# A change to a kernel

A Trainium2 kernel in raw Bass. Each change is traced through the code before it is run; then its result is given, and at the end why.

## The inputs

From the reference program:

~~~python
kernel_name = 'mk_perceiver_d2_seqx_r8_9b854c'
~~~

The reference program's inputs, by name, type and shape:

~~~text
x: float32 [128, 32, 128]
ctx_1024: float32 [128, 257, 128]
mask_1x1xSxS2_fk0: float32 [1, 1, 32, 257]
mask_BxS2_bk0: bool [128, 257]
L0_attn_w_qkv: float32 [128, 3072]
L0_attn_w_out: float32 [1024, 128]
L0_attn_b_out: float32 [128]
L0_ffn_ln1_weight: float32 [128]
L0_ffn_ln1_bias: float32 [128]
L0_ffn_ln2_weight: float32 [128]
L0_ffn_ln2_bias: float32 [128]
L0_ffn_qkv_weight: float32 [192, 128]
L0_ffn_proj_weight: float32 [128, 128]
L0_ffn_router_weight: float32 [128, 8]
L0_ffn_moe_w1: float32 [8, 128, 256]
L0_ffn_moe_w2: float32 [8, 256, 128]
L1_xattn_Wq: float32 [128, 128]
L1_xattn_Wk: float32 [128, 128]
L1_xattn_Wv: float32 [128, 128]
L1_xattn_Wo: float32 [128, 128]
L1_attn_norm_w: float32 [128]
L1_attn_Wq: float32 [128, 1024]
L1_attn_Wkv: float32 [128, 1024]
L1_attn_Wout: float32 [512, 128]
L1_attn_q_gamma: float32 [16, 64]
L1_attn_k_gamma: float32 [8, 64]
L1_ffn_w1s: float32 [128, 512]
L1_ffn_w2s: float32 [128, 512]
L1_ffn_w3s: float32 [512, 128]
L1_ffn_W1: float32 [8, 128, 512]
L1_ffn_W2: float32 [8, 128, 512]
L1_ffn_W3: float32 [8, 512, 128]
L1_ffn_Wg: float32 [128, 8]
~~~

## The kernel

This version passes the check below. Parts that the changes do not touch are left out, as marked.

~~~python
from contextlib import ExitStack
import numpy as np
import concourse.bass as bass
from concourse import mybir
ALU = mybir.AluOpType
ACT = mybir.ActivationFunctionType
F32 = mybir.dt.float32
U8 = mybir.dt.uint8
U32 = mybir.dt.uint32
AX = mybir.AxisListType.X
P = 128
B, S, D = 128, 32, 128
NT = B * S // P
BT = P // S
# ... lines 15 to 19 left out
ST = NT + 8
# ... lines 21 to 23 left out
def steps(eng, n, body, ways=2):
# ... lines 25 to 31 left out
def wait(eng, sem, value):
    if isinstance(value, int) and value <= 0:
        return
    eng.wait_ge(sem, value)
def wait_apart(eng, sem, value):
    wait(eng, sem, value)
    if not isinstance(value, int):
        eng.wait_ge(sem, 1)
def ts(t, w):
    return bass.ds(t * w, w)
# ... lines 42 to 44 left out
        def _(sp):
            for s in sems:
                sp.sem_clear(s)
class Core:
    def __init__(self, nc, ctx):
        self.semaphore = lambda name: ctx.enter_context(nc.semaphore(name))
def warm_up(pe, k, bank, n):
    for _ in range(n):
# ... lines 53 to 63 left out
        block = ctx.enter_context(nc.Block())
# ... lines 65 to 96 left out
        block = ctx.enter_context(nc.Block())
        @block.sync
        def _(sp):
            sp.dma_start(k.X[:, :, :], x.rearrange("(t b) s h -> (b s) t h", b=BT)).then_inc(xl, 16)
            for dst, src in consts:
                sp.dma_start(dst, src).then_inc(cl, 16)
            sp.wait_ge(cl, 16 * len(consts))
# ... lines 104 to 113 left out
        def sb(name, shape, dt=F32):
            return ctx.enter_context(nc.sbuf_tensor("glu_" + name, shape, dt))
        sems = []
        def sem(name):
            sems.append(ctx.enter_context(nc.semaphore("glu_" + name)))
            return sems[-1]
        WAYS = 4
# ... lines 121 to 123 left out
        xT = [sb(f"xT{i}", [P, P]) for i in range(2)]
        ge = [sb(f"gelu{i}", [P, JZ]) for i in range(2)]
        gh = [sb(f"gh{i}", [P, JZ]) for i in range(2)]
        gT = [sb(f"gh_T{i}", [JC, NJ * P]) for i in range(2)]
        pX, pG, pY, pH = k.bank[0], k.bank[5], k.bank[6], k.bank[7]
        pC = k.bank[1:5]
        landed = [sem(f"ctx_landed{i}") for i in range(WAYS)]
        normed = sem("x_normed")
        turned = sem("x_transposed")
        xt_ready = sem("xT_copied")
# ... lines 134 to 138 left out
        g_turned = sem("gh_transposed")
        gt_ready = sem("gh_T_copied")
        y_ready = sem("y_ready")
        added = sem("residual_chain")
        next_loaded = sem("next_weights_loaded")
        ctx.callback(clear_semaphores, nc, sems)
        block = ctx.enter_context(nc.Block())
        @block.sync
        def _(sp):
            def load(t, slot):
                sp.dma_start(cN[slot][:, :, :, :], ctxN[t]).then_inc(landed[slot], 16)
# ... lines 150 to 172 left out
            def transpose(t, slot):
                pe.wait_ge(normed, t + 1)
                wait(pe, xt_ready, t)
                pe.transpose(pX[:, 0:P], xn[slot % 2][:, :], k.ident[:, :]).then_inc(turned, 1)
# ... lines 177 to 239 left out
            def g_copy(t, slot):
                act.wait_ge(g_turned, t + 1)
                wait(act, y_ready, t - 1)
                act.activation(gT[slot % 2][:, :], pG[0:JC, 0:NJ * P], ACT.Copy).then_inc(gt_ready, 1)
# ... lines 244 to 270 left out
            def gate(t, slot):
                dve.wait_ge(ge_ready, t + 1)
                wait(dve, g_turned, t - 1)
                dve.tensor_tensor(gh[slot % 2][:, :], ge[slot % 2][:, :], pH[:, 0:JZ], ALU.mult).then_inc(gh_ready, 1)
            def add(t, slot):
                dve.wait_ge(y_ready, t + 1)
                residual_tile(dve, k, t, pY[:, 0:D], added, 2 * t)
# ... lines 278 to 296 left out
def spread(ap, n):
    return ap.unsqueeze(2).broadcast_to([ap.shape[0], ap.shape[1], n])
# ... lines 299 to 305 left out
        def sb(name, shape, dt=F32):
            return ctx.enter_context(nc.sbuf_tensor("lin_" + name, shape, dt))
        sems = []
        def sem(name):
            sems.append(ctx.enter_context(nc.semaphore("lin_" + name)))
            return sems[-1]
        xn = [sb(f"xn{i}", [P, D]) for i in range(2)]
        xT = [sb(f"xT{i}", [P, P]) for i in range(2)]
# ... lines 314 to 327 left out
        pB = k.bank[4:8]
        OC, MC = slice(0, P), slice(P, 2 * P)
        pA, pX, pY = pB[0:2], pB[2], pB[3]
        next_loaded = sem("next_weights_loaded")
        normed = sem("x_normed")
        turned = sem("x_transposed")
        xt_ready = sem("xT_copied")
# ... lines 335 to 342 left out
        a_made, a_copied = sem("A_made"), sem("A_copied")
        o_made, o_copied = sem("o_made"), sem("o_copied")
        y_made, pe_waited = sem("y_made"), sem("pe_waited")
        added = sem("residual_chain")
        ctx.callback(clear_semaphores, nc, sems)
        block = ctx.enter_context(nc.Block())
        @block.sync
        def _(sp):
            for dst, src in ahead:
                sp.dma_start(dst, src).then_inc(next_loaded, 16)
            sp.wait_ge(next_loaded, 16 * len(ahead))
# ... lines 354 to 445 left out
            def x_copy(t, slot):
                act.wait_ge(turned, t + 1)
                wait(act, v_made, 2 * (t - 2) + 2)
                act.activation(xT[slot][:, :], pX[:, MC], ACT.Copy).then_inc(xt_ready, 1)
# ... lines 450 to 521 left out
            def add(t):
                dve.wait_ge(y_made, t + 1)
                dve.wait_ge(biased, t + 1)
                residual_tile(dve, k, t, pY[:, MC], added, 2 * t)
# ... lines 526 to 568 left out
def stage_clamped_attention(nc, k, w_q, w_kv, wo, gam, nw, mask, slots, ahead):
# ... lines 570 to 575 left out
    with ExitStack() as ctx:
        def sb(name, shape, dt=F32):
            return ctx.enter_context(nc.sbuf_tensor("gqa_" + name, shape, dt))
        sems = []
        def sem(name):
            sems.append(ctx.enter_context(nc.semaphore("gqa_" + name)))
            return sems[-1]
# ... lines 583 to 586 left out
        xT = [sb(f"xT{i}", [P, P]) for i in range(2)]
# ... lines 588 to 609 left out
        normed, turned, xt_ready = sem("x_normed"), sem("x_transposed"), sem("xT_copied")
# ... lines 611 to 616 left out
        ot_made, ot_copied, y_made = sem("o_transposed"), sem("oT_copied"), sem("y_made")
        added = sem("residual_chain")
# ... lines 619 to 622 left out
        block = ctx.enter_context(nc.Block())
# ... lines 624 to 742 left out
        def _(act):
            def x_copy(t, slot):
                act.wait_ge(turned, t + 1)
                wait(act, kv_made, 2 * (t - 2) + 2)
                act.activation(xT[slot][:, :], pKV[1][:, 0:P], ACT.Copy, scale=nw[:, 0:1]).then_inc(xt_ready, 1)
# ... lines 748 to 865 left out
            def add(t):
                dve.wait_ge(y_made, t + 1)
                residual_tile(dve, k, t, pQ[0][:, 0:D], added, 2 * t)
# ... lines 869 to 910 left out
def stage_norm_transpose(nc, k, name, src, rows, wb=None, wr=None, hidden=False):
    with ExitStack() as ctx:
        def sb(nm, shape, dt=F32):
            return ctx.enter_context(nc.sbuf_tensor(f"{name}_{nm}", shape, dt))
        def sem(nm):
            return k.semaphore(f"{name}_{nm}")
        pT, pL = k.bank[0:3], k.bank[3]
        normed, turned, copied, kept = sem("normed"), sem("transposed"), sem("copied"), sem("hidden_kept")
        rstd = k.MS if hidden else k.RSTD
        l_made, l_copied = sem("logits_made"), sem("logits_copied")
        block = ctx.enter_context(nc.Block())
# ... lines 922 to 955 left out
def stage_batch_attention(nc, k, w_q, w_k, w_v, hdiag, cadd):
# ... lines 957 to 959 left out
    with ExitStack() as ctx:
        def sb(name, shape, dt=F32):
            return ctx.enter_context(nc.sbuf_tensor("bat_" + name, shape, dt))
        sems = []
        def sem(name):
            sems.append(ctx.enter_context(nc.semaphore("bat_" + name)))
            return sems[-1]
# ... lines 967 to 976 left out
        pS, pT, pO, pF = k.bank[0:4], k.bank[4:6], k.bank[6], k.bank[7]
# ... lines 978 to 980 left out
        ones_set, scaled = sem("ones_set"), sem("head_diag_scaled")
# ... lines 982 to 988 left out
        block = ctx.enter_context(nc.Block())
# ... lines 990 to 1177 left out
def stage_projection(nc, k, w):
    with ExitStack() as ctx:
        def sb(name, shape, dt=F32):
            return ctx.enter_context(nc.sbuf_tensor("prj_" + name, shape, dt))
        def sem(name):
            return k.semaphore("prj_" + name)
        at = [sb(f"o_T{i}", [P, P]) for i in range(2)]
        pY = k.bank[0:2]
        staged, made, chain, summed = (sem(n) for n in (
            "o_staged", "made", "chain", "x_summed"))
        block = ctx.enter_context(nc.Block())
        @block.scalar
        def _(act):
            def body(t, slot, first, last):
                wait_apart(act, made, t - 1)
                act.activation(at[slot][:, :], k.AT[:, t, :], ACT.Copy).then_inc(staged, 1)
            steps(act, NT, body)
        @block.tensor
        def _(pe):
            def body(t, slot, first, last):
                pe.wait_ge(staged, t + 1)
                wait(pe, chain, 2 * (t - 2) + 1)
                pe.matmul(pY[slot][:, 0:D], at[slot][:, :], w[:, :], start=True, stop=True).then_inc(made, 1)
            steps(pe, NT, body)
# ... lines 1202 to 1210 left out
        def _(pool):
            def body(t, slot, first, last):
                wait_apart(pool, chain, 2 * t + 1)
                pool.tensor_tensor(k.X[:, t, :], k.X[:, t, :], k.HID[:, t, :], ALU.add).then_inc(summed, 1)
            steps(pool, NT, body)
# ... lines 1216 to 1220 left out
def stage_route_two(nc, k, low, down):
    E = 8
    CAP = -(-(B * S * 2 * 5) // (E * 4))
    with ExitStack() as ctx:
        def sb(name, shape, dt=F32):
            return ctx.enter_context(nc.sbuf_tensor("top2_" + name, shape, dt))
        def sem(name):
            return k.semaphore("top2_" + name)
        ones = sb("ones", [P, P])
        top, top2, tot = sb("top", [P, NT]), sb("top2", [P, NT]), sb("total", [P, NT])
        pr, tmp, oh, sel = (sb(n, [P, NT, E]) for n in ("probs", "tmp", "onehot", "selected"))
        acc = [sb(f"prefix{i}", [P, NT, E]) for i in range(2)]
        pR, pC = k.bank[0], k.bank[1]
        ones_set, chain, exped, sel_ready, ranked = (sem(n) for n in (
            "ones_set", "chain", "exp_done", "selected_ready", "ranks_made"))
        shifted = sem("shifted")
        block = ctx.enter_context(nc.Block())
        @block.gpsimd
        def _(pool):
            pool.memset(ones[:, :], 1.0).then_inc(ones_set, 1)
        @block.scalar
        def _(act):
            act.wait_ge(shifted, 1)
            act.activation(pr[:, :, :], pr[:, :, :], ACT.Exp).then_inc(exped, 1)
        @block.tensor
        def _(pe):
            pe.wait_ge(ones_set, 1)
            pe.wait_ge(sel_ready, 1)
            pe.matmul(pR[:, 0:NT * E], low[:, :], sel[:, :, :], start=True, stop=True)
            pe.matmul(pC[:, 0:NT * E], ones[:, :], sel[:, :, :], start=True, stop=True).then_inc(ranked, 1)
        @block.vector
        def _(dve):
            count = [0]
            def link(ins):
                ins.then_inc(chain, 1)
                count[0] += 1
                dve.wait_ge(chain, count[0])
            link(dve.tensor_reduce(top[:, :], k.LG[:, :, :], AX, ALU.max))
            dve.tensor_tensor(pr[:, :, :], k.LG[:, :, :], spread(top[:, :], E), ALU.subtract).then_inc(shifted, 1)
# ... lines 1260 to 1271 left out
            dve.tensor_tensor(sel[:, :, :], sel[:, :, :], oh[:, :, :], ALU.add).then_inc(sel_ready, 1)
            dve.wait_ge(sel_ready, 1)
# ... lines 1274 to 1276 left out
            dve.wait_ge(ranked, 1)
# ... lines 1278 to 1289 left out
def stage_experts_two(nc, k, w1, w2):
    E, F = 8, 256
    NF = F // P
    TB = 4
    NB = NT // TB
    with ExitStack() as ctx:
        def sb(name, shape, dt=F32):
            return ctx.enter_context(nc.sbuf_tensor("moe_" + name, shape, dt))
        sems = []
        def sem(name):
            sems.append(ctx.enter_context(nc.semaphore("moe_" + name)))
            return sems[-1]
        ge = [sb(f"gelu{i}", [P, NF, TB * P]) for i in range(2)]
        pH = (k.bank[0:2], k.bank[2:4])
        pY = k.bank[4:6]
        h_made, gelued, y_made, added, stats = (sem(n) for n in ("h_made", "gelu_done", "y_made", "added", "stats"))
        ctx.callback(clear_semaphores, nc, sems)
        block = ctx.enter_context(nc.Block())
# ... lines 1308 to 1313 left out
        def _(pe):
            def h(b, e):
                n = E * b + e
                wait(pe, gelued, NF * (n - 1))
                for c in range(NF):
                    pe.matmul(pH[e % 2][c][:, :], w1[:, e, c * P:(c + 1) * P], k.LT[:, ts(b, TB), :],
                              start=True, stop=True).then_inc(h_made, 1)
            def y(n, e):
                pe.wait_ge(gelued, NF * n + NF)
                wait(pe, added, TB * (n - 1))
# ... lines 1324 to 1327 left out
                m.then_inc(y_made, 1)
# ... lines 1329 to 1337 left out
        def _(act):
            def body(b, first, last):
                for e in range(E):
                    n = E * b + e
                    wait(act, y_made, n - 1)
                    for c in range(NF):
                        act.wait_ge(h_made, NF * n + c + 1)
                        act.activation(ge[e % 2][:, c, :], pH[e % 2][c][:, :], ACT.Gelu_apprx_tanh)\
                            .then_inc(gelued, 1)
            blocks(act, body)
        @block.vector
        def _(dve):
            def body(b, first, last):
                for e in range(E):
                    n = E * b + e
                    dve.wait_ge(y_made, n + 1)
                    for i in range(TB):
                        t = b * TB + i
                        if e:
                            dve.wait_ge(added, TB * n - TB + i + 1)
                        dve.scalar_tensor_tensor(out=k.X[:, t, :], in0=pY[e % 2][:, i * D:(i + 1) * D],
                                                 scalar=k.COMB[:, t, e:e + 1], in1=k.X[:, t, :],
                                                 op0=ALU.mult, op1=ALU.add).then_inc(added, 1)
                wait_apart(dve, added, TB * (E * b + E))
# ... lines 1362 to 1394 stand in the diff
            def link(ins):
# ... lines 1396 to 1404 stand in the diff
            link(dve.tensor_copy(acc[0][:, :, :], in_tile))
            d, a = 1, 0
            while d < NT:
# ... lines 1408 to 1413 stand in the diff
            link(dve.tensor_reduce(ends[0][:, :], full[:, :, :], AX, ALU.add))
            link(dve.tensor_copy(need[:, :], ends[0][:, :]))
            d, n = 1, 0
            while d < E:
# ... lines 1418 to 1427 stand in the diff
            link(dve.tensor_tensor(tmp[:, :, :], tmp[:, :, :], ahead, ALU.add))
            link(dve.tensor_tensor(tmp[:, :, :], tmp[:, :, :], need[:, :].unsqueeze(1).broadcast_to([P, NT, E]),
# ... lines 1430 to 1668 stand in the diff
    with ExitStack() as ctx:
        def sb(name, shape, dt=F32):
            return ctx.enter_context(nc.sbuf_tensor("xat_" + name, shape, dt))
        sems = []
        def sem(name):
            sems.append(ctx.enter_context(nc.semaphore("xat_" + name)))
            return sems[-1]
        wq, wqr, wk, wv, wo, qtab, cosk, sink, hdiag, mask = preloaded
        woh = sb("w_out_of_head", [P, QH, P])
# ... lines 1678 to 1681 left out
        xT = [sb(f"xT{i}", [P, P]) for i in range(2)]
# ... lines 1683 to 1702 left out
        landed = [sem("ctx_landed0"), sem("ctx_landed1")]
        pad_landed = [sem("pad_landed0"), sem("pad_landed1")]
        normed, turned, xt_ready = sem("x_normed"), sem("x_transposed"), sem("xT_copied")
        q_made, q_mult, q_sum, q_spread = (sem(n) for n in ("q_made", "q_multiplied", "q_rotated", "q_spread"))
        kept, ck_ready, mkept, padded, mb_ready, negated = (sem(n) for n in (
# ... lines 1708 to 1713 left out
        y_made, added = sem("y_made"), sem("residual_chain")
        dve_waited, pool_waited = sem("dve_waited"), sem("pool_waited")
        ctx.callback(clear_semaphores, nc, sems)
        block = ctx.enter_context(nc.Block())
# ... lines 1718 to 1722 left out
        def half(t, slot):
            return t // 2 if isinstance(t, int) else (t - slot) // 2
        @block.sync
        def _(sp):
            def load(t, slot, first, last):
                wait(sp, kept, t - 1)
                wait(sp, padded, t - 1)
                sp.dma_start(pad[slot][:, :, :], d["xat_pad"][t].partition_broadcast(P)).then_inc(pad_landed[slot], 16)
                wait(sp, v_made, BT * (t - 1))
                wait(sp, ck_ready, t - 1)
                sp.dma_start(cT[slot][:, :, :], d["ctxT"][t]).then_inc(landed[slot], 16)
            steps(sp, NT, load)
            for dst, src in ahead:
                sp.dma_start(dst, src).then_inc(next_loaded, 16)
            sp.wait_ge(next_loaded, 16 * len(ahead))
# ... lines 1738 to 1873 left out
        def _(act):
            def x_copy(t, slot, at):
                act.wait_ge(turned, t + 1)
                wait(act, q_made, t - 1)
                act.activation(xT[slot][:, :], unit_bank(*at)[:, 0:P], ACT.Copy).then_inc(xt_ready, 1)
# ... lines 1879 to 2021 left out
            def add(t, at):
                dve.wait_ge(y_made, t + 1)
                residual_tile(dve, k, t, unit_bank(*at)[:, 0:P], added, 2 * t)
# ... lines 2025 to 2073 left out
def build(nc, a, out):
    with ExitStack() as ctx:
        k = Core(nc, ctx)
        def sb(name, shape, dt=F32):
            return ctx.enter_context(nc.sbuf_tensor(name, shape, dt))
        k.psum = ctx.enter_context(nc.psum_tensor("bank", [P, 8, 512], F32))
        k.bank = [k.psum[:, i, :] for i in range(8)]
        k.X = sb("X", [P, NT, D])
# ... lines 2082 to 2088 left out
        k.ident = sb("ident", [P, P])
# ... lines 2090 to 2093 left out
        low, down = sb("earlier_rows", [P, P]), sb("countdown", [P, 8])
        load_phase(nc, k, a["x"], [(k.ident[:, :], a["ident"])])
        with ExitStack() as early:
            def eb(name, shape):
                return early.enter_context(nc.sbuf_tensor(name, shape, F32))
# ... lines 2099 to 2123 left out
            with ExitStack() as moe:
                k.HID = moe.enter_context(nc.sbuf_tensor("hidden", [P, NT, D], F32))
                k.LT = moe.enter_context(nc.sbuf_tensor("ln_T", [P, NT, P], F32))
                k.AT = moe.enter_context(nc.sbuf_tensor("attn_T", [P, NT, P], F32))
                deviation_phase(nc, k, "ln3", twice=True)
                stage_norm_transpose(nc, k, "ln3b", k.X, k.AT, ln_b, hidden=True)
                stage_batch_attention(nc, k, *bat)
                stage_projection(nc, k, wproj)
                deviation_phase(nc, k, "ln3c")
                stage_norm_transpose(nc, k, "ln3d", k.HID, k.AT, ln_d, router)
                stage_route_two(nc, k, low, down)
                stage_experts_two(nc, k, *moe_w)
            deviation_phase(nc, k, "ln4")
            stage_cross_attention(nc, k, a, xat, for_clamped)
# ... lines 2138 to 2158 stand in the diff
    o["ident"] = np.eye(P, dtype=np.float32)
    ctx = np.zeros((B, JP, D), np.float32)
    ctx[:, :J] = g["ctx_1024"]
    o["ctxT"] = ctx.reshape(NT, BT, JP, D).transpose(0, 3, 1, 2)
    ctx_rows = np.zeros((NT, JR, BT, NJ, D), np.float32)
    ctx_rows[:, :JC] = ctx.reshape(NT, BT, NJ, JC, D).transpose(0, 3, 1, 2, 4)
    o["ctxN"] = ctx_rows
    row = np.arange(P)
    o["lin_wqkv"] = g["L0_attn_w_qkv"].reshape(D, 3, 2, 512)
# ... lines 2168 to 2182 left out
    o["bat_wproj"] = g["L0_ffn_proj_weight"].T
    o["bat_head_diag"] = ((row[:, None] % 32) // 8 == np.arange(4)[None]).astype(np.float32)
    o["bat_causal"] = np.where(row[:, None] >= row[None], 0.0, -1e30).astype(np.float32)
    o["moe_ln1"] = np.stack([g["L0_ffn_ln1_weight"], g["L0_ffn_ln1_bias"]], 1)
    o["moe_ln2"] = np.stack([g["L0_ffn_ln2_weight"], g["L0_ffn_ln2_bias"]], 1)
    o["moe_router"] = g["L0_ffn_router_weight"]
    o["earlier"] = (row[:, None] < row[None]).astype(np.float32)
    o["countdown"] = np.tile(np.arange(8, 0, -1, dtype=np.float32), (P, 1))
    o["moe_w1"] = g["L0_ffn_moe_w1"].transpose(1, 0, 2)
# ... lines 2192 to 2199 stand in the diff
    swap = np.arange(P) ^ 1
    m = g["L1_xattn_Wq"].T
    o["xat_wq"], o["xat_wq_rot"] = m, m[:, swap]
    o["xat_wk"], o["xat_wv"], o["xat_wo"] = g["L1_xattn_Wk"].T, g["L1_xattn_Wv"].T, g["L1_xattn_Wo"].T
    inv = (1.0 / 10000.0 ** (np.arange(0, 8, 2, dtype=np.float32) / 8)).astype(np.float32)
    angle = np.arange(J, dtype=np.float32)[:, None] * np.concatenate([inv, inv])[None]
    sign = np.where(np.arange(8) % 2, 1.0, -1.0)
    cos, sin = np.tile(np.cos(angle).T, (16, 1)), np.tile((np.sin(angle) * sign).T, (16, 1))
    o["xat_cos_k"], o["xat_sin_k"] = cos.astype(np.float32), sin[swap].astype(np.float32)
# ... lines 2209 to 2230 left out
~~~

## The check

Each version is built for the chip and then run in the instruction-level simulator with its race detector on. The run must end, and the outputs must be finite and agree with the reference within bounds. A version can fail by a data race, a semaphore race, a deadlock, NaN or inf, wrong values, a read of memory that it has not written, or a refusal by the build. The simulator fills memory that was never written with NaN and refuses most reads of bytes that still belong to an earlier tile.

## Change 1, to the kernel above

~~~diff
--- before.py
+++ after.py
@@ -1362,33 +1362,191 @@
                 for i in range(TB):
                     dve.bn_stats(k.BNS[:, b * TB + i, :], k.X[:, b * TB + i, :]).then_inc(stats, 1)
             blocks(dve, body)
-def stage_route_one(nc, k, low, down, at):
-    E = 8
+def stage_routed_experts(nc, k, low, down, at, shared, w12, w3, rows, results, out):
+    E, F = 8, 512
+    NF = F // P
+    TB = 4
+    NB, FIRST = NT // TB, 6
+    WAYS = 4
+    GROUPS = ((0, 8), (8, 16), (16, 24), (24, 28), (28, 32))
+    v1, v2, v3 = shared
     with ExitStack() as ctx:
         def sb(name, shape, dt=F32):
-            return ctx.enter_context(nc.sbuf_tensor("top1_" + name, shape, dt))
+            return ctx.enter_context(nc.sbuf_tensor(name, shape, dt))
+        sems = []
         def sem(name):
-            return k.semaphore("top1_" + name)
-        ones = sb("ones", [P, P])
-        sel, tmp = sb("selected", [P, NT, E]), sb("tmp", [P, NT, E])
-        acc = [sb(f"prefix{i}", [P, NT, E]) for i in range(2)]
-        top = sb("top", [P, NT])
-        need, full = sb("tokens_of", [P, E]), sb("tiles_compared", [P, E, NT])
-        ends = [sb(f"ends{i}", [P, E]) for i in range(2)]
-        past, te = sb("tiles_past", [P, ST, E]), sb("tile_expert", [P, ST])
-        pR, pC = k.bank[0], k.bank[1]
-        chain, ones_set, sel_ready, ranked = (sem(n) for n in (
-            "chain", "ones_set", "selected_ready", "ranks_made"))
+            sems.append(ctx.enter_context(nc.semaphore("last_" + name)))
+            return sems[-1]
+        ones = sb("top_ones", [P, P])
+        sel, tmp = sb("top_selected", [P, NT, E]), sb("top_tmp", [P, NT, E])
+        acc = [sb(f"top_prefix{i}", [P, NT, E]) for i in range(2)]
+        top = sb("top_top", [P, NT])
+        need, full = sb("top_tokens_of", [P, E]), sb("top_tiles_compared", [P, E, NT])
+        ends = [sb(f"top_ends{i}", [P, E]) for i in range(2)]
+        past, te = sb("top_tiles_past", [P, ST, E]), sb("top_tile_expert", [P, ST])
+        sa = [sb(f"glx_gelu{i}", [P, TB * P]) for i in range(2)]
+        sg = [sb(f"glx_gh{i}", [P, TB * P]) for i in range(2)]
+        xr = [sb(f"slt_rows{i}", [P, D]) for i in range(WAYS)]
+        xT = [sb(f"slt_xT{i}", [P, P]) for i in range(2)]
+        ta = [sb(f"slt_gelu{i}", [P, F]) for i in range(2)]
+        tg = [sb(f"slt_gh_T{i}", [P, F]) for i in range(2)]
+        we = [sb(f"slt_w{i}", [P, 2, F]) for i in range(2)]
+        yo = [sb(f"slt_y{i}", [P, D]) for i in range(2)]
+        pA, pB, pSY, pT = k.bank[0:2], k.bank[2:4], k.bank[4:6], k.bank[4:6]
+        pR, pC, pY = k.bank[6], k.bank[7], k.bank[6:8]
+        chain, ones_set, sel_ready, ranked, slots_known = (sem(n) for n in (
+            "chain", "ones_set", "selected_ready", "ranks_made", "slots_known"))
+        a_made, b_made, gelued, gated, sy_made, added = (sem(n) for n in (
+            "a_made", "b_made", "gelu_done", "gated", "shared_y_made", "shared_added"))
+        scattered, summed, kept = sem("rows_scattered"), sem("results_added"), sem("out_stored")
+        gathered = [sem(f"gathered{g}") for g in range(len(GROUPS))]
+        landed = [sem(f"rows_landed{i}") for i in range(WAYS)]
+        stored = [sem(f"y_stored{i}") for i in range(2)]
+        turned, xt_ready, picked, h_made, t_gelued, t_gated, y_made, y_copied = (sem(n) for n in (
+            "x_transposed", "xT_copied", "weights_picked", "h_made", "tile_gelu_done", "tile_gated", "y_made", "y_copied"))
+        ctx.callback(clear_semaphores, nc, sems)
         block = ctx.enter_context(nc.Block())
+        @block.sync
+        def _(sp):
+            def load(t, slot):
+                sp.dma_start(xr[slot][:, :], rows[ts(t, P), :]).then_inc(landed[slot], 16)
+            sp.wait_ge(scattered, 16 * NT)
+            for t in range(WAYS):
+                load(t, t)
+            with sp.Fori(0, ST // WAYS - 1) as i:
+                for w in range(WAYS):
+                    sp.wait_ge(turned, WAYS * i + w + 1)
+                    load(WAYS * i + w + WAYS, w)
+            rows_of = out.rearrange("(t b) s h -> (b s) t h", b=BT)
+            for g, (lo, hi) in enumerate(GROUPS):
+                sp.wait_ge(summed, g + 1)
+                sp.dma_start(rows_of[:, lo:hi, :], k.X[:, lo:hi, :]).then_inc(kept, 16)
+            sp.wait_ge(kept, 16 * len(GROUPS))
         @block.gpsimd
         def _(pool):
             pool.memset(ones[:, :], 1.0).then_inc(ones_set, 1)
+            pool.wait_ge(slots_known, 1)
+            for t in range(NT):
+                pool.indirect_dma_start(rows, bass.IndirectOffsetOnAxis(k.SLOT[:, t:t + 1], 0), k.XN[:, t, :],
+                                        None).then_inc(scattered, 16)
+            pool.wait_ge(scattered, 16 * NT)
+            with pool.Fori(0, ST // 2) as i:
+                for w in range(2):
+                    wait_apart(pool, y_copied, 2 * i + w + 1)
+                    pool.dma_start(results[ts(2 * i + w, P), :], yo[w][:, :]).then_inc(stored[w], 16)
+            pool.wait_ge(stored[0], 8 * ST)
+            pool.wait_ge(stored[1], 8 * ST)
+            for g, (lo, hi) in enumerate(GROUPS):
+                for t in range(lo, hi):
+                    pool.indirect_dma_start(k.XN[:, t, :], None, results,
+                                            bass.IndirectOffsetOnAxis(k.SLOT[:, t:t + 1], 0)).then_inc(gathered[g], 16)
         @block.tensor
         def _(pe):
-            pe.wait_ge(ones_set, 1)
-            pe.wait_ge(sel_ready, 1)
-            pe.matmul(pR[:, 0:NT * E], low[:, :], sel[:, :, :], start=True, stop=True)
-            pe.matmul(pC[:, 0:NT * E], ones[:, :], sel[:, :, :], start=True, stop=True).then_inc(ranked, 1)
+            def ab(b, c):
+                n = b * NF + c
+                x = k.LT[:, ts(b, TB), :]
+                wait(pe, gated, n - 1)
+                pe.matmul(pA[c % 2][:, :], v1[:, c * P:(c + 1) * P], x, start=True, stop=True).then_inc(a_made, 1)
+                pe.matmul(pB[c % 2][:, :], v2[:, c * P:(c + 1) * P], x, start=True, stop=True).then_inc(b_made, 1)
+            def shared_y(b, c):
+                pe.wait_ge(gated, b * NF + c + 1)
+                if c == 0:
+                    wait(pe, added, TB * (b - 1))
+                for i in range(TB):
+                    m = pe.matmul(pSY[b % 2][:, i * D:(i + 1) * D], sg[c % 2][:, i * P:(i + 1) * P], v3[:, c, :],
+                                  start=(c == 0 and i == 0), stop=(c == NF - 1 and i == TB - 1),
+                                  skip_group_check=True)
+                m.then_inc(sy_made, 1)
+            def ranks():
+                pe.wait_ge(ones_set, 1)
+                pe.wait_ge(sel_ready, 1)
+                pe.matmul(pR[:, 0:NT * E], low[:, :], sel[:, :, :], start=True, stop=True)
+                pe.matmul(pC[:, 0:NT * E], ones[:, :], sel[:, :, :], start=True, stop=True).then_inc(ranked, 1)
+            def transpose(t, slot):
+                pe.wait_ge(landed[slot], 16 * (t // WAYS + 1) if isinstance(t, int) else
+                           16 * ((t - slot) // WAYS + 1))
+                wait(pe, xt_ready, t - 1)
+                pe.transpose(pT[slot % 2][:, 0:P], xr[slot][:, :], k.ident[:, :]).then_inc(turned, 1)
+            def h(t, slot):
+                pe.wait_ge(xt_ready, t + 1)
+                pe.wait_ge(picked, t + 1)
+                wait(pe, t_gated, t - 1)
+                for half, bank in enumerate((pA, pB)):
+                    for c in range(NF):
+                        m = pe.matmul(bank[slot % 2][:, c * P:(c + 1) * P], we[slot % 2][:, half, c * P:(c + 1) * P],
+                                      xT[slot % 2][:, :], start=True, stop=True)
+                    m.then_inc(h_made, 1)
+            def y(t, slot):
+                e = pe.value_load(k.TE[0:1, ts(t, 1)], min_val=0, max_val=E - 1)
+                pe.wait_ge(t_gated, t + 1)
+                wait(pe, y_copied, t - 1)
+                for c in range(NF):
+                    m = pe.matmul(pY[slot % 2][:, 0:D], tg[slot % 2][:, c * P:(c + 1) * P],
+                                  w3[:, bass.ds(e * F + c * D, D)], start=(c == 0), stop=(c == NF - 1))
+                m.then_inc(y_made, 1)
+            def body(t, slot, first, last):
+                if first:
+                    transpose(t, slot)
+                if not last:
+                    transpose(t + 1, (slot + 1) % WAYS)
+                h(t, slot)
+                if not first:
+                    y(t - 1, (slot - 1) % WAYS)
+                if last:
+                    y(t, slot)
+            for b in range(FIRST):
+                for c in range(NF):
+                    ab(b, c)
+                    if c:
+                        shared_y(b, c - 1)
+                    elif b:
+                        shared_y(b - 1, NF - 1)
+                    if b == 0 and c == 0:
+                        ranks()
+            shared_y(FIRST - 1, NF - 1)
+            pe.wait_ge(added, TB * FIRST)
+            pe.wait_ge(slots_known, 1)
+            steps(pe, ST, body, WAYS)
+            for b in range(FIRST, NB):
+                for c in range(NF):
+                    ab(b, c)
+                    if c:
+                        shared_y(b, c - 1)
+                    elif b > FIRST:
+                        shared_y(b - 1, NF - 1)
+            shared_y(NB - 1, NF - 1)
+        @block.scalar
+        def _(act):
+            def shared_gelu(n, slot):
+                act.wait_ge(a_made, n + 1)
+                wait(act, gated, n - 1)
+                act.activation(sa[slot][:, :], pA[slot][:, :], ACT.Gelu).then_inc(gelued, 1)
+            def x_copy(t, slot):
+                act.wait_ge(turned, t + 1)
+                wait(act, h_made, 2 * (t - 1))
+                act.activation(xT[slot % 2][:, :], pT[slot % 2][:, 0:P], ACT.Copy).then_inc(xt_ready, 1)
+            def y_copy(t, slot):
+                act.wait_ge(y_made, t + 1)
+                half = t // 2 if isinstance(t, int) else (t - slot % 2) // 2
+                wait(act, stored[slot % 2], 16 * half)
+                act.activation(yo[slot % 2][:, :], pY[slot % 2][:, 0:D], ACT.Copy).then_inc(y_copied, 1)
+            def body(t, slot, first, last):
+                if first:
+                    x_copy(t, slot)
+                if not last:
+                    x_copy(t + 1, (slot + 1) % WAYS)
+                act.wait_ge(h_made, 2 * t + 1)
+                wait(act, t_gated, t - 1)
+                act.activation(ta[slot % 2][:, :], pA[slot % 2][:, :], ACT.Gelu).then_inc(t_gelued, 1)
+                if not first:
+                    y_copy(t - 1, (slot - 1) % WAYS)
+                if last:
+                    y_copy(t, slot)
+            for n in range(NF * FIRST):
+                shared_gelu(n, n % 2)
+            steps(act, ST, body, WAYS)
+            for n in range(NF * FIRST, NF * NB):
+                shared_gelu(n, n % 2)
         @block.vector
         def _(dve):
             count = [0]
@@ -1396,9 +1554,38 @@
                 ins.then_inc(chain, 1)
                 count[0] += 1
                 dve.wait_ge(chain, count[0])
+            def gate(b, c):
+                n = b * NF + c
+                dve.wait_ge(gelued, n + 1)
+                dve.wait_ge(b_made, n + 1)
+                wait(dve, sy_made, n - 1)
+                dve.tensor_tensor(sg[c % 2][:, :], sa[c % 2][:, :], pB[c % 2][:, :], ALU.mult).then_inc(gated, 1)
+            def add(b):
+                dve.wait_ge(sy_made, NF * b + NF)
+                dve.tensor_tensor(k.X[:, ts(b, TB), :], k.X[:, ts(b, TB), :],
+                                  pSY[b % 2][:, :].rearrange("p (i d) -> p i d", d=D), ALU.add).then_inc(added, TB)
+            def sum_results(g, lo, hi):
+                dve.wait_ge(gathered[g], 16 * (hi - lo))
+                dve.tensor_tensor(k.X[:, lo:hi, :], k.X[:, lo:hi, :], k.XN[:, lo:hi, :], ALU.add).then_inc(summed, 1)
+            def pick(t, slot):
+                e = dve.value_load(k.TE[0:1, ts(t, 1)], min_val=0, max_val=E - 1)
+                wait(dve, h_made, 2 * (t - 1))
+                dve.tensor_copy(we[slot % 2][:, :, :], w12[:, ts(e, 2), :]).then_inc(picked, 1)
+            def body(t, slot, first, last):
+                if first:
+                    dve.wait_ge(slots_known, 1)
+                    pick(t, slot)
+                if not last:
+                    pick(t + 1, (slot + 1) % WAYS)
+                dve.wait_ge(t_gelued, t + 1)
+                dve.wait_ge(h_made, 2 * t + 2)
+                wait(dve, y_made, t - 1)
+                dve.tensor_tensor(tg[slot % 2][:, :], ta[slot % 2][:, :], pB[slot % 2][:, :],
+                                  ALU.mult).then_inc(t_gated, 1)
             link(dve.tensor_reduce(top[:, :], k.LG[:, :, :], AX, ALU.max))
             first_of(dve, link, tmp[:, :, :], sel[:, :, :], k.LG[:, :, :], top[:, :], down[:, :])
             dve.sem_inc(sel_ready, 1)
+            gate(0, 0)
             dve.wait_ge(ranked, 1)
             in_tile = pC[:, 0:NT * E].rearrange("p (t e) -> p t e", e=E)
             ahead = pR[:, 0:NT * E].rearrange("p (t e) -> p t e", e=E)
@@ -1408,6 +1595,7 @@
                 link(dve.tensor_copy(acc[1 - a][:, 0:d, :], acc[a][:, 0:d, :]))
                 link(dve.tensor_tensor(acc[1 - a][:, d:, :], acc[a][:, d:, :], acc[a][:, 0:NT - d, :], ALU.add))
                 d, a = 2 * d, 1 - a
+            gate(0, 1)
             link(dve.tensor_scalar(need[:, :], acc[a][:, NT - 1, :], 1.0 / P, None, ALU.mult))
             link(dve.tensor_tensor(full[:, :, :], spread(need[:, :], NT),
                                    at[:, 0:NT].unsqueeze(1).broadcast_to([P, E, NT]), ALU.is_gt))
@@ -1418,10 +1606,7 @@
                 link(dve.tensor_copy(ends[1 - n][:, 0:d], ends[n][:, 0:d]))
                 link(dve.tensor_tensor(ends[1 - n][:, d:], ends[n][:, d:], ends[n][:, 0:E - d], ALU.add))
                 d, n = 2 * d, 1 - n
-            link(dve.tensor_tensor(past[:, :, :], ends[n][:, :].unsqueeze(1).broadcast_to([P, ST, E]),
-                                   spread(at[:, :], E), ALU.is_le))
-            link(dve.tensor_reduce(te[:, :], past[:, :, :], AX, ALU.add))
-            link(dve.tensor_scalar(k.TE[:, :], te[:, :], float(E - 1), None, ALU.min))
+            gate(0, 2)
             link(dve.tensor_tensor(need[:, :], ends[n][:, :], need[:, :], ALU.subtract))
             link(dve.tensor_scalar(need[:, :], need[:, :], float(P), None, ALU.mult))
             link(dve.tensor_tensor(tmp[:, :, :], acc[a][:, :, :], in_tile, ALU.subtract))
@@ -1430,239 +1615,27 @@
                                    ALU.add))
             link(dve.tensor_tensor(tmp[:, :, :], tmp[:, :, :], sel[:, :, :], ALU.mult))
             link(dve.tensor_reduce(top[:, :], tmp[:, :, :], AX, ALU.add))
-            link(dve.tensor_copy(k.SLOT[:, :], top[:, :]))
-def stage_shared_expert(nc, k, part, shared, rows, out=None):
-    F = 512
-    NF = F // P
-    TB = 4
-    NB = NT // TB // 2
-    GROUP = NT // 4
-    w1, w2, w3 = shared
-    with ExitStack() as ctx:
-        def sb(name, shape, dt=F32):
-            return ctx.enter_context(nc.sbuf_tensor(f"glx{part}_" + name, shape, dt))
-        sems = []
-        def sem(name):
-            sems.append(ctx.enter_context(nc.semaphore(f"glx{part}_" + name)))
-            return sems[-1]
-        ga = [sb(f"gelu{i}", [P, TB * P]) for i in range(2)]
-        gh = [sb(f"gh{i}", [P, TB * P]) for i in range(2)]
-        pA, pB, pY = k.bank[0:2], k.bank[2:4], k.bank[4:6]
-        a_made, b_made, gelued, gated, y_made, added = (sem(n) for n in (
-            "a_made", "b_made", "gelu_done", "gated", "y_made", "added"))
-        scattered, summed, stored = sem("rows_scattered"), sem("results_added"), sem("out_stored")
-        gathered = [sem(f"gathered{g}") for g in range(4)]
-        ctx.callback(clear_semaphores, nc, sems)
-        block = ctx.enter_context(nc.Block())
-        @block.sync
-        def _(sp):
-            if part:
-                rows_of = out.rearrange("(t b) s h -> (b s) t h", b=BT)
-                for g in range(4):
-                    r = slice(GROUP * g, GROUP * g + GROUP)
-                    sp.wait_ge(summed, g + 1)
-                    sp.dma_start(rows_of[:, r, :], k.X[:, r, :]).then_inc(stored, 16)
-                sp.wait_ge(stored, 64)
-        @block.gpsimd
-        def _(pool):
-            if part == 0:
-                for t in range(NT):
-                    pool.indirect_dma_start(rows, bass.IndirectOffsetOnAxis(k.SLOT[:, t:t + 1], 0), k.XN[:, t, :],
-                                            None).then_inc(scattered, 16)
-                pool.wait_ge(scattered, 16 * NT)
-            else:
-                for t in range(NT):
-                    pool.indirect_dma_start(k.XN[:, t, :], None, rows,
-                                            bass.IndirectOffsetOnAxis(k.SLOT[:, t:t + 1], 0))\
-                        .then_inc(gathered[t // GROUP], 16)
-        @block.tensor
-        def _(pe):
-            def ab(b, c):
-                n = b * NF + c
-                x = k.LT[:, TB * (NB * part + b):TB * (NB * part + b) + TB, :]
-                wait(pe, gated, n - 1)
-                pe.matmul(pA[c % 2][:, :], w1[:, c * P:(c + 1) * P], x, start=True, stop=True).then_inc(a_made, 1)
-                pe.matmul(pB[c % 2][:, :], w2[:, c * P:(c + 1) * P], x, start=True, stop=True).then_inc(b_made, 1)
-            def y(b, c):
-                pe.wait_ge(gated, b * NF + c + 1)
-                if c == 0:
-                    wait(pe, added, TB * (b - 1))
-                for i in range(TB):
-                    m = pe.matmul(pY[b % 2][:, i * D:(i + 1) * D], gh[c % 2][:, i * P:(i + 1) * P], w3[:, c, :],
-                                  start=(c == 0 and i == 0), stop=(c == NF - 1 and i == TB - 1),
-                                  skip_group_check=True)
-                m.then_inc(y_made, 1)
-            for b in range(NB):
-                for c in range(NF):
-                    ab(b, c)
-                    if c:
-                        y(b, c - 1)
-                    elif b:
-                        y(b - 1, NF - 1)
-            y(NB - 1, NF - 1)
-        @block.scalar
-        def _(act):
-            for n in range(NB * NF):
-                act.wait_ge(a_made, n + 1)
-                wait(act, gated, n - 1)
-                act.activation(ga[n % 2][:, :], pA[n % 2][:, :], ACT.Gelu).then_inc(gelued, 1)
-        @block.vector
-        def _(dve):
-            def gate(b, c):
-                n = b * NF + c
-                dve.wait_ge(gelued, n + 1)
-                dve.wait_ge(b_made, n + 1)
-                wait(dve, y_made, n - 1)
-                dve.tensor_tensor(gh[c % 2][:, :], ga[c % 2][:, :], pB[c % 2][:, :], ALU.mult).then_inc(gated, 1)
-            def add(b):
-                t = TB * (NB * part + b)
-                dve.wait_ge(y_made, NF * b + NF)
-                dve.tensor_tensor(k.X[:, t:t + TB, :], k.X[:, t:t + TB, :],
-                                  pY[b % 2][:, :].rearrange("p (i d) -> p i d", d=D), ALU.add).then_inc(added, TB)
-            def results(g):
-                r = slice(GROUP * g, GROUP * g + GROUP)
-                dve.wait_ge(gathered[g], 16 * GROUP)
-                dve.wait_ge(added, TB * min(NB, max(0, 2 * g - 2)))
-                dve.tensor_tensor(k.X[:, r, :], k.X[:, r, :], k.XN[:, r, :], ALU.add).then_inc(summed, 1)
-            for b in range(NB):
+            link(dve.tensor_tensor(past[:, :, :], ends[n][:, :].unsqueeze(1).broadcast_to([P, ST, E]),
+                                   spread(at[:, :], E), ALU.is_le))
+            link(dve.tensor_reduce(te[:, :], past[:, :, :], AX, ALU.add))
+            link(dve.tensor_scalar(k.TE[:, :], te[:, :], float(E - 1), None, ALU.min))
+            dve.tensor_copy(k.SLOT[:, :], top[:, :]).then_inc(slots_known, 1)
+            gate(0, 3)
+            for b in range(1, FIRST):
                 for c in range(NF):
                     gate(b, c)
-                    if c == 1 and b:
+                    if c == 1:
                         add(b - 1)
-                    if c == 2 and b and part:
-                        results(b - 1)
+            add(FIRST - 1)
+            steps(dve, ST, body, WAYS)
+            for b in range(FIRST, NB):
+                for c in range(NF):
+                    gate(b, c)
+                    if c == 1 and b > FIRST:
+                        add(b - 1)
             add(NB - 1)
-            if part:
-                results(3)
-def stage_slot_tiles(nc, k, w1, w2, w3, xs, ys):
-    F = 512
-    NF = F // P
-    WAYS = 4
-    with ExitStack() as ctx:
-        def sb(name, shape, dt=F32):
-            return ctx.enter_context(nc.sbuf_tensor("slt_" + name, shape, dt))
-        sems = []
-        def sem(name):
-            sems.append(ctx.enter_context(nc.semaphore("slt_" + name)))
-            return sems[-1]
-        xr = [sb(f"rows{i}", [P, D]) for i in range(WAYS)]
-        xT = [sb(f"xT{i}", [P, P]) for i in range(2)]
-        ga, gh, gT = ([sb(f"{n}{i}", [P, F]) for i in range(2)] for n in ("gelu", "gh", "gh_T"))
-        yo = [sb(f"y{i}", [P, D]) for i in range(2)]
-        pT, pA, pB, pG, pY = k.bank[0:2], k.bank[2:4], k.bank[4:6], k.bank[6], k.bank[7]
-        landed = [sem(f"rows_landed{i}") for i in range(WAYS)]
-        stored = [sem(f"y_stored{i}") for i in range(2)]
-        turned, xt_ready, h_made, gelued, gated, g_turned, g_ready, y_made, y_copied = (sem(n) for n in (
-            "x_transposed", "xT_copied", "h_made", "gelu_done", "gated", "gh_transposed", "gh_T_copied",
-            "y_made", "y_copied"))
-        ctx.callback(clear_semaphores, nc, sems)
-        block = ctx.enter_context(nc.Block())
-        @block.sync
-        def _(sp):
-            def load(t, slot):
-                sp.dma_start(xr[slot][:, :], xs[ts(t, P), :]).then_inc(landed[slot], 16)
-            for t in range(WAYS):
-                load(t, t)
-            with sp.Fori(0, ST // WAYS - 1) as i:
-                for w in range(WAYS):
-                    sp.wait_ge(turned, WAYS * i + w + 1)
-                    load(WAYS * i + w + WAYS, w)
-        @block.gpsimd
-        def _(pool):
-            with pool.Fori(0, ST // 2) as i:
-                for w in range(2):
-                    wait_apart(pool, y_copied, 2 * i + w + 1)
-                    pool.dma_start(ys[ts(2 * i + w, P), :], yo[w][:, :]).then_inc(stored[w], 16)
-            pool.wait_ge(stored[0], 8 * ST)
-            pool.wait_ge(stored[1], 8 * ST)
-        @block.tensor
-        def _(pe):
-            def expert(t):
-                return pe.value_load(k.TE[0:1, ts(t, 1)], min_val=0, max_val=7)
-            def transpose(t, slot):
-                pe.wait_ge(landed[slot], 16 * (t // WAYS + 1) if isinstance(t, int) else
-                           16 * ((t - slot) // WAYS + 1))
-                wait(pe, xt_ready, t - 1)
-                pe.transpose(pT[slot % 2][:, 0:P], xr[slot][:, :], k.ident[:, :]).then_inc(turned, 1)
-            def h(t, slot):
-                e = expert(t)
-                pe.wait_ge(xt_ready, t + 1)
-                wait(pe, gated, t - 1)
-                pe.matmul(pA[slot % 2][:, :], xT[slot % 2][:, :], w1[:, ts(e, F)], start=True,
-                          stop=True).then_inc(h_made, 1)
-                pe.matmul(pB[slot % 2][:, :], xT[slot % 2][:, :], w2[:, ts(e, F)], start=True,
-                          stop=True).then_inc(h_made, 1)
-            def g_transpose(t, slot):
-                pe.wait_ge(gated, t + 1)
-                wait(pe, g_ready, t)
-                for c in range(NF):
-                    m = pe.transpose(pG[:, c * P:(c + 1) * P], gh[slot % 2][:, c * P:(c + 1) * P], k.ident[:, :])
-                m.then_inc(g_turned, 1)
-            def y(t, slot):
-                e = expert(t)
-                pe.wait_ge(g_ready, t + 1)
-                wait(pe, y_copied, t)
-                for c in range(NF):
-                    m = pe.matmul(pY[:, 0:D], gT[slot % 2][:, c * P:(c + 1) * P], w3[:, bass.ds(e * F + c * D, D)],
-                                  start=(c == 0), stop=(c == NF - 1))
-                m.then_inc(y_made, 1)
-            def body(t, slot, first, last):
-                if first:
-                    transpose(t, slot)
-                if not last:
-                    transpose(t + 1, (slot + 1) % WAYS)
-                h(t, slot)
-                if not isinstance(t, int) or t >= 2:
-                    y(t - 2, (slot - 2) % WAYS)
-                if not first:
-                    g_transpose(t - 1, (slot - 1) % WAYS)
-                if last:
-                    y(t - 1, (slot - 1) % WAYS)
-                    g_transpose(t, slot)
-                    y(t, slot)
-            steps(pe, ST, body, WAYS)
-        @block.scalar
-        def _(act):
-            def x_copy(t, slot):
-                act.wait_ge(turned, t + 1)
-                wait(act, h_made, 2 * (t - 1))
-                act.activation(xT[slot % 2][:, :], pT[slot % 2][:, 0:P], ACT.Copy).then_inc(xt_ready, 1)
-            def y_copy(t, slot):
-                act.wait_ge(y_made, t + 1)
-                half = t // 2 if isinstance(t, int) else (t - slot % 2) // 2
-                wait(act, stored[slot % 2], 16 * half)
-                act.activation(yo[slot % 2][:, :], pY[:, 0:D], ACT.Copy).then_inc(y_copied, 1)
-            def body(t, slot, first, last):
-                if first:
-                    x_copy(t, slot)
-                if not last:
-                    x_copy(t + 1, (slot + 1) % WAYS)
-                act.wait_ge(h_made, 2 * t + 1)
-                wait(act, gated, t - 1)
-                act.activation(ga[slot % 2][:, :], pA[slot % 2][:, :], ACT.Gelu).then_inc(gelued, 1)
-                if not isinstance(t, int) or t >= 2:
-                    y_copy(t - 2, (slot - 2) % WAYS)
-                if last:
-                    y_copy(t - 1, (slot - 1) % WAYS)
-                    y_copy(t, slot)
-            steps(act, ST, body, WAYS)
-        @block.vector
-        def _(dve):
-            def g_copy(t, slot):
-                dve.wait_ge(g_turned, t + 1)
-                wait(dve, y_made, t - 1)
-                dve.tensor_copy(gT[slot % 2][:, :], pG[:, :]).then_inc(g_ready, 1)
-            def body(t, slot, first, last):
-                dve.wait_ge(gelued, t + 1)
-                dve.wait_ge(h_made, 2 * t + 2)
-                wait(dve, g_turned, t - 1)
-                dve.tensor_tensor(gh[slot % 2][:, :], ga[slot % 2][:, :], pB[slot % 2][:, :],
-                                  ALU.mult).then_inc(gated, 1)
-                if not first:
-                    g_copy(t - 1, (slot - 1) % WAYS)
-                if last:
-                    g_copy(t, slot)
-            steps(dve, ST, body, WAYS)
+            for g, (lo, hi) in enumerate(GROUPS):
+                sum_results(g, lo, hi)
 def stage_cross_attention(nc, k, d, preloaded, ahead):
     G, QH, HD = 4, 4, 8
     PADDED = 1e9
@@ -2138,21 +2111,18 @@
         k.SLOT = sb("slot_of_token", [P, NT], U32)
         k.TE = sb("expert_of_tile", [P, ST], U32)
         counts, router = sb("counts", [P, ST]), sb("glx_router", [P, 8])
-        w1, w2, w3 = (sb(f"expert_w{i}", [P, 8 * 512]) for i in (1, 2, 3))
+        w12, w3 = sb("expert_w12", [P, 16, 512]), sb("expert_w3", [P, 8 * 512])
         shared = [sb("shared_w1", [P, 512]), sb("shared_w2", [P, 512]), sb("shared_w3", [P, 4, D])]
         for_last = [(counts[:, :], a["counts"]), (router[:, :], a["glx_router"]),
                     (shared[0][:, :], a["glx_shared1"][0]), (shared[1][:, :], a["glx_shared2"][0]),
                     (shared[2][:, :, :], a["glx_shared3"][0]),
-                    (w1[:, :], a["glx_w1"]), (w2[:, :], a["glx_w2"]), (w3[:, :], a["glx_w3"])]
+                    (w12[:, :, :], a["glx_w12"]), (w3[:, :], a["glx_w3"])]
         deviation_phase(nc, k, "ln5", rms=True)
         stage_clamped_attention(nc, k, *gqa, a["slot_rows"], for_last)
         k.LT, k.XN = sb("ln6_T", [P, NT, P]), sb("rows_normed", [P, NT, D])
         deviation_phase(nc, k, "ln6")
         stage_norm_transpose(nc, k, "ln6a", k.X, k.XN, wr=router)
-        stage_route_one(nc, k, low, down, counts)
-        stage_shared_expert(nc, k, 0, shared, a["slot_rows"])
-        stage_slot_tiles(nc, k, w1, w2, w3, a["slot_rows"], a["slot_results"])
-        stage_shared_expert(nc, k, 1, shared, a["slot_results"], out)
+        stage_routed_experts(nc, k, low, down, counts, shared, w12, w3, a["slot_rows"], a["slot_results"], out)
 def layouts(i):
     g = {n: np.ascontiguousarray(v) for n, v in i.items()}
     o = {"x": g["x"]}
@@ -2192,8 +2162,7 @@
     o["moe_w2"] = g["L0_ffn_moe_w2"].reshape(8, 2, P, D).transpose(2, 0, 1, 3)
     o["counts"] = np.tile(np.arange(ST, dtype=np.float32), (P, 1))
     o["glx_router"] = g["L1_ffn_Wg"]
-    o["glx_w1"] = g["L1_ffn_W1"].transpose(1, 0, 2).reshape(P, -1)
-    o["glx_w2"] = g["L1_ffn_W2"].transpose(1, 0, 2).reshape(P, -1)
+    o["glx_w12"] = np.stack([g["L1_ffn_W1"], g["L1_ffn_W2"]], 1).transpose(2, 0, 1, 3).reshape(P, 16, 512)
     o["glx_w3"] = g["L1_ffn_W3"].reshape(8, 4, P, D).transpose(2, 0, 1, 3).reshape(P, -1)
     o["glx_shared1"], o["glx_shared2"] = g["L1_ffn_w1s"][None], g["L1_ffn_w2s"][None]
     o["glx_shared3"] = g["L1_ffn_w3s"].reshape(1, 4, P, D).transpose(0, 2, 1, 3)
~~~

### Trace

1. The diff, hunk by hunk.
- `stage_route_one`, `stage_shared_expert` and `stage_slot_tiles` become `stage_routed_experts`. It has new tiles `sa`, `sg`, `ta`, `tg`, `we`, and banks pA 0-1, pB 2-3, pSY and pT both 4-5, pR 6, pC 7, pY 6-7.
- SP loads `xr`, then stores `out` in five GROUPS. Pool scatters, stores results and gathers. PE, ACT and DVE run shared blocks 0-5, the 40 tiles, then blocks 6-7.
- DVE routing gets `gate(0, 0..3)` between links. TE is now written directly before SLOT, and SLOT signals `slots_known`.
- The old loops go, including `results(g)` and its wait on `added`. `sum_results` replaces it.
- `build` and `layouts` fuse w1 and w2 into `w12` [P, 16, 512].

2. Weight layout. Does `w12[:, ts(e, 2), :]` pick the right pair? The stack gives [8, 2, D, 512], and the transpose and reshape put W1 of expert e at index 2e and W2 at 2e+1. `we[slot % 2][:, half, c*P:...]` as stationary against `xT` gives a transposed hidden chunk of 128 features by 128 tokens, so `tg` can be the stationary operand of `y` directly. The removed hidden-layer transposes are no longer needed.

3. Banks 6 and 7. Could `y(0)` overwrite the rank results? DVE reads `in_tile` and `ahead` inside linked operations that precede `dve.tensor_copy(k.SLOT[:, :], top[:, :]).then_inc(slots_known, 1)`. PE runs `pe.wait_ge(slots_known, 1)` before `steps`. TE is linked before SLOT too, so the PE and DVE value loads see it. This closes.

4. Banks 4 and 5. `pe.wait_ge(added, TB * FIRST)` asks for 24, so adds 0-5 have read pSY before the first transpose. On return, `shared_y(6, 0)` writes bank 4. Every x copy was waited for by `h` through `xt_ready` t+1, up to 40. Its `start` at c=0, i=0 clears the written bits of the bank, and the later column groups then overwrite, so the transposes leave no sums behind.

5. Routing interleave: can it block? PE issues `ab(0,0)`, then `ranks()`, which needs `sel_ready`. DVE gives that before `gate(0, 0)`. `gate(0,0)` needs gelued 1 and b_made 1, both available. `ab(0,2)` needs gated 1. `gate(0,2)` needs sy_made 1, which comes after gated 1. `gate(0,3)` needs sy_made 2, produced after gated 2. No cycle appears.

6. Tile loop, t = 0, 20, 39.
- `x_copy(t)` waits h_made 2(t-1), that is 38 at t=20, so h(18) has read xT[0].
- `pick(20)` has the same bound for we[0].
- `h(20)` waits t_gated 19, so the gate of tile 18 is done with pB[0], and the Gelu before it with pA[0].
- `tg` waits y_made 19. `y(20)` waits y_copied 19.
- `y_copy(39)` waits stored[1] at 16*19, the 19 earlier stores of that way.
- The four `start=True, stop=True` matmuls per bank are single groups on disjoint columns. The Trainium skill's PSUM page says a first matmul clears bits and not data, so they do not damage one another.

7. Leaving the loop. `ab(6,0)` writes pA[0] after PE waited t_gated 40 for `y(39)`. The ACT Gelu of shared n=24 needs gated 23, long met. This closes through the PE wait.

8. DRAM. SP waits scattered 512 before loading rows. Pool waits stored[0] and stored[1] at 320 = 16*20 before gathering. The gathers overwrite XN after the scatters that read it have been waited for. Both reuses are ordered.

9. Space: the weights keep their 48 KiB. The new tiles come to roughly 35 KiB against about 16 KiB of the old slot stage, a modest growth, and `hidden` and `attn_T` belong to a scope already closed. The full total cannot be formed from the printed lines.

10. The end of the DVE program. `add(b)` writes `k.X[:, ts(b, TB), :]` and increments `added` by 4. Then `sum_results` waits only `dve.wait_ge(gathered[g], 16 * (hi - lo))` and both reads and writes `k.X[:, lo:hi, :]`. Is each X tile ordered after its `add`? For blocks 0-5, PE waited added 24 and DVE later waited on PE work, so X[0:24] is ordered.

11. Block 6 covers X[24:28]. `shared_y(7, 0)` waits only added 24, so no PE wait sees 28. Later DVE gates are waited for by PE, and `add(7)` waits sy_made 32. That gives an indirect path only if a later DVE completion counts for an earlier one.

12. Block 7 covers X[28:32]. `add(NB - 1)` raises added to 32, and no instruction on any engine waits for 32. `sum_results(4, 28, 32)` waits gathered[4] = 64. That descends from `stored`, hence from `y_copied` of the tiles, all of which precede `add(7)` and carry no news of it. `summed` is waited for only by SP. Do sums 0-3 between them order the two? They occupy the queue without any wait on `added`.

13. Does one engine's queue suffice? The Trainium skill's VectorE page says the drain does not make a same-engine read after write safe and that a semaphore is needed. It also notes that one intervening operation hid the stale read in measurement, which concerns values rather than declared ordering. The kernel's own practice is strict: `link` waits on every dependent step, and the MoE stage waits `added` four operations back. The removed `results(g)` held `dve.wait_ge(added, TB * min(NB, max(0, 2 * g - 2)))`, exactly this edge, and nothing replaces it.

14. Weighing. Routing, banks and tile slots close. The X[28:32] read and rewrite after `add(7)` has no semaphore edge on any schedule. The values would probably come out right, so the likely report is from the race detector: a data race on `k.X`. The remaining doubt is whether the detector accepts DVE queue order here.

Verdict before the run: it fails with a data race (chance of passing: 13 in 100).

### Result

The version failed with a data race.

~~~text
RaceCondition: Single-core race (core 0)
READ(X) without proper synchronization with prior op WRITE(X) which is DVE instruction #4577, but this READ is only synchronized with DVE instructions through #4576.
Prior Instruction I-14627 : DVE TensorTensor out=[dt.float32@X_set+3584:[[4096, 128], [1, 512]]] in=[dt.float32@X_set+3584:[[4096, 128], [1, 512]], dt.float32@bank_set+2560:[[4096, 128], [1, 512]]] op=AluOpType.add  update:S[last_shared_added]+=4
Current Instruction I-14637 : DVE TensorTensor wait:S[last_gathered4]>=64 out=[dt.float32@X_set+3584:[[4096, 128], [1, 512]]] in=[dt.float32@X_set+3584:[[4096, 128], [1, 512]], dt.float32@rows_normed_set+3584:[[4096, 128], [1, 512]]] op=AluOpType.add  update:S[last_results_added]++1
~~~

## Trying a fix

Step 12 found it: offset 3584 is 28 * 128, so I-14627 is `add(7)`, which reads bank 5 and writes `X[28:32]`. I-14637 is `sum_results(4, 28, 32)`, with only its `gathered4` wait of 64. It needs `added` at 32.

~~~diff
--- before.py
+++ after.py
@@ -1635,4 +1635,5 @@
                         add(b - 1)
             add(NB - 1)
+            dve.wait_ge(added, TB * NB)
             for g, (lo, hi) in enumerate(GROUPS):
                 sum_results(g, lo, hi)
~~~

Eight adds of 4 bring `added` to 32, and all are issued before the wait, so it is met without a deadlock and orders every add before the first sum. No other increment of `added` follows. The message stands almost at the end of the DVE program, where only the five stores of `out` depend on it through `summed`. A fault that this one hid, or wrong values at the end, remains the doubt. Chance of passing: 90 in 100.

The patched version passed the check.

The run confirms that the missing edge was the `added` wait: the patched version passed, though it was not run on a chip. The patch cures the fault with a true completion edge. Placed before the loop, the wait also holds sums 0 to 3 for the completion of `add(7)`, whose tiles they do not touch. No other printed place needs the same wait.

## Why change 1 failed

The deciding rule, from the message and the VectorE page of the Trainium skill: DVE program order alone does not order a dependent read after a write. A wait that DVE itself passes, or an explicit drain, must cover the completion of the writer, by the writer's own increment or that of a later DVE compute instruction; here no wait of DVE rested on anything later than #4576, and the write is #4577. Before the change, `dve.wait_ge(added, TB * min(NB, max(0, 2 * g - 2)))` supplied it; the last call waited for all four adds of its part. That page also measured one intervening DVE operation as removing the stale read, and four sums intervene here, so harm on a chip is unclear.

The trace in hindsight. The forecast was right, and by the reported cause. Steps 12 and 13 decided it and hold: one found the count that no instruction waits for, the other named the removed wait. The result settles step 14's doubt: the checker does not accept DVE queue order alone. Step 11's path for block 6 fits the message, since `add(6)` precedes the last gates. Step 9 left the space total unformed; the version built, and the patched version adds no tile.

To carry over. When stages are merged and a final accumulate runs on the engine that wrote the same tiles, check that some wait of that engine covers the completion of the last write, by its own increment or by that of a later compute instruction of the engine; a wait on DMA arrival of the other operand does not when that DMA does not descend from the write.
